# A change to a kernel

A Trainium2 kernel in Tile. Each change is traced through the code before it is run; then its result is given, and at the end why.

## The inputs

The reference program's inputs, by name, type and shape:

~~~text
L0_attn_x: float32 [8, 512, 128]
L0_attn_w_norm: float32 [128]
L0_attn_W_in: float32 [128, 96]
L0_attn_b_in: float32 [96]
L0_attn_W_x: float32 [32, 32]
L0_attn_b_x: float32 [32]
L0_attn_W_dt: float32 [32, 32]
L0_attn_b_dt: float32 [32]
L0_attn_W_out: float32 [32, 128]
L0_attn_b_out: float32 [128]
L0_ffn_W_r: float32 [128, 128]
L0_ffn_W_k: float32 [128, 128]
L0_ffn_W_v: float32 [128, 128]
L0_ffn_mu_r: float32 [128]
L0_ffn_mu_k: float32 [128]
L1_attn_f_in_proj: float32 [512, 128]
L1_attn_f_conv_w: float32 [256, 1, 4]
L1_attn_f_conv_b: float32 [256]
L1_attn_f_x_proj: float32 [96, 256]
L1_attn_f_dt_w: float32 [256, 64]
L1_attn_f_dt_b: float32 [256]
L1_attn_f_A_log: float32 [256, 16]
L1_attn_f_D: float32 [256]
L1_attn_f_out_proj: float32 [128, 256]
L1_attn_b_in_proj: float32 [512, 128]
L1_attn_b_conv_w: float32 [256, 1, 4]
L1_attn_b_conv_b: float32 [256]
L1_attn_b_x_proj: float32 [96, 256]
L1_attn_b_dt_w: float32 [256, 64]
L1_attn_b_dt_b: float32 [256]
L1_attn_b_A_log: float32 [256, 16]
L1_attn_b_D: float32 [256]
L1_attn_b_out_proj: float32 [128, 256]
L1_attn_ln_g: float32 [128]
L1_attn_ln_b: float32 [128]
L1_ffn_Wg: float32 [128, 8]
L1_ffn_We: float32 [128, 128]
L1_ffn_be: float32 [128]
L2_attn_Wq: float32 [128, 128]
L2_attn_Wkv: float32 [256, 128]
L2_attn_Wo: float32 [128, 128]
L2_ffn_Wr: float32 [128, 16]
L2_ffn_Wg: float32 [16, 128, 64]
L2_ffn_Wu: float32 [16, 128, 64]
L2_ffn_Wd: float32 [16, 64, 128]
L2_ffn_Sg: float32 [128, 128]
L2_ffn_Su: float32 [128, 128]
L2_ffn_Sd: float32 [128, 128]
L3_attn_Wqkv: float32 [384, 128]
L3_attn_bqkv: float32 [384]
L3_attn_Wo: float32 [128, 128]
L3_attn_bo: float32 [128]
L3_attn_wq: float32 [8]
L3_attn_wk: float32 [8]
L3_ffn_gate_W: float32 [128, 8]
L3_ffn_gate_b: float32 [8]
L3_ffn_expert_W: float32 [8, 128, 128]
L3_ffn_expert_b: float32 [8, 128]
~~~

## The kernel

This version passes the check below. Parts that the changes do not touch are left out, as marked.

~~~python
import bisect
import heapq
from contextlib import ExitStack
import numpy as np
import concourse.bass as bass
import concourse.tile as tile
from concourse import mybir
from concourse._compat import with_exitstack
from concourse.masks import make_identity
F32 = mybir.dt.float32
F32R = mybir.dt.float32r
BF16 = mybir.dt.bfloat16
AF = mybir.ActivationFunctionType
ALU = mybir.AluOpType
AX = mybir.AxisListType
PSUM = bass.MemoryType.PSUM
P = 128
NB = 8
T = 512
NJ = 4
# ... lines 21 to 23 left out
class Space:
    def __init__(self, name, tiles, again=None):
        self.name, self.tiles, self.again = name, tiles, again
        self.first, self.taken = [], 0
    def reserve(self, bufs, here):
        self.free = list(range(len(self.tiles)))
        for b in bufs:
            b.turn, b.last = min(o.n for o in b.users if o in here), max(o.n for o in b.users if o in here)
        bufs.sort(key=lambda b: b.turn)
        self.turns = [b.turn for b in bufs]
        self.held = np.zeros(len(bufs), int)
        for k, b in enumerate(bufs):
            b.at, b.end = k, bisect.bisect_right(self.turns, b.last)
# ... lines 37 to 47 stand in the diff
    def drop(self, b, first):
        self.free.append(b.slot)
# ... lines 50 to 56 left out
        self.first = [Buf(None) for t in self.tiles]
# ... lines 58 to 60 left out
        self.space, self.slot, self.tag, self.place = space, None, None, None
        self.users, self.reads, self.writes = [], [], []
# ... lines 63 to 68 left out
    def rearrange(self, *a, **k):
        return View(self.buf, self.ap.rearrange(*a, **k))
    def unsqueeze(self, k):
        return View(self.buf, self.ap.unsqueeze(k))
    def to_broadcast(self, k):
        return View(self.buf, self.ap.to_broadcast(k))
    def bitcast(self, dt):
        return View(self.buf, self.ap.bitcast(dt))
# ... lines 77 to 80 left out
        dims, off = self.ap.ap, self.ap.offset
        if self.buf.space is not None and self.buf.space.name in DRAM:
# ... lines 83 to 114 left out
class Op:
    def __init__(self, n, batch):
        self.n, self.batch, self.forms, self.width = n, batch, {}, 1
        self.preds, self.succs, self.bufs = set(), [], []
        self.start = self.end = None
# ... lines 120 to 127 stand in the diff
    def add(self, forms):
        op = self.open
        if op is None or (op.forms and set(op.forms) != set(forms)):
            op = Op(len(self.ops), self.batch)
            self.ops.append(op)
            if self.open is not None:
                op.width = self.open.width
                self.open = op
        elif not op.forms:
# ... lines 137 to 144 stand in the diff
        outs = [kw["out"]] if "out" in kw else [args[0]]
        ins = [v for v in list(args[1 if "out" not in kw else 0:]) + [v for k, v in kw.items() if k != "out"] if isinstance(v, View)]
        for v in ins:
            self.touch(op, v, False)
        for v in outs:
            if isinstance(v, View):
                self.touch(op, v, True)
# ... lines 152 to 167 left out
        if b.space is not None and b not in op.bufs:
# ... lines 169 to 172 left out
    def schedule(self, ops, prio):
        here, left = set(ops), {}
        for op in ops:
            op.succs, op.start, op.prio = [], None, prio(op)
            op.wait = len(op.preds)
            op.ready = dict.fromkeys(op.forms, 0.0)
            for p in op.preds:
                p.succs.append(op)
# ... lines 181 to 186 stand in the diff
        by_prio = sorted(ops, key=lambda o: -o.prio)
        by_pos, near = {}, {}
# ... lines 189 to 194 stand in the diff
        free = dict.fromkeys(ENGINES, 0.0)
        queues = {e: [] for e in ENGINES}
        self.first = todo[0].n
        events, count = [], 0
        dma, table, tick, cols, warm = 0.0, None, 0, 0.0, False
# ... lines 200 to 206 left out
        for op in ops:
            if not op.wait:
                arrive(op, 0.0)
        done, now = 0, 0.0
        while events:
            now = events[0][0]
            while events and events[0][0] <= now:
                what = heapq.heappop(events)[2]
# ... lines 215 to 220 stand in the diff
                by_prio.pop()
            for b, l in by_pos.items():
# ... lines 223 to 230 stand in the diff
                    pick = None
                    k = 0
                    while k < len(q):
                        op = q[k][2]
                        if op.start is not None:
                            del q[k]
# ... lines 237 to 243 stand in the diff
                            k += 1
                            continue
# ... lines 246 to 254 stand in the diff
                    if pick is None:
                        break
                    op = q.pop(pick)[2]
# ... lines 258 to 263 stand in the diff
                        free[e] = now + 475.0
                        t0 = max(now + 1125.0, dma)
# ... lines 266 to 285 left out
                    for s in op.succs:
                        if s not in here:
                            continue
                        s.wait -= 1
                        for f in s.forms:
                            s.ready[f] = max(s.ready[f], end + lag(e, f))
                        if not s.wait:
# ... lines 293 to 301 left out
        if done != len(ops):
            stuck = [o for o in ops if o.start is None]
            raise RuntimeError(f"{len(stuck)} of {len(ops)} stuck: " + str([(o.n, o.batch, o.forms, [b.space.name for b in o.bufs if b.slot is None]) for o in stuck if not o.wait][:6]))
# ... lines 305 to 313 stand in the diff
            eng = getattr(self.nc, op.engine)
            for fn, args, kw in op.forms[op.engine]:
                getattr(eng, fn)(*[value(a) for a in args], **{k: value(a) for k, a in kw.items()})
class Engine:
    def __init__(self, plan, engines):
# ... lines 319 to 324 stand in the diff
TICK, WARM = 3413.0, 3060.0
# ... lines 326 to 334 left out
def width(v):
    n = 1
    for k in v.shape[1:]:
        n *= k
    return n
def psum(v):
    return isinstance(v, View) and v.buf.space is not None and v.buf.space.name == "ps"
def operands(args, kw):
    return [v for v in list(args) + list(kw.values()) if hasattr(v, "shape")]
def counted(fn, args, kw):
    if fn == "transpose":
        return width(args[0]) * 2.0
    rows = args[2].shape[0]
    return width(args[0]) * (4.0 if args[2].ap.dtype == F32 else 1.0) * rows / 128.0
def cost(e, fn, args, kw):
    vs = operands(args, kw)
# ... lines 351 to 372 stand in the diff
        self.plan, self.width = plan, width
    def __enter__(self):
        op = Op(None, self.plan.batch)
        op.width = self.width
        self.plan.open = op
    def __exit__(self, *a):
# ... lines 379 to 386 stand in the diff
        self.layers, self.nb = list(layers), nb
        self.plan = self.nc = Plan(tc.nc)
# ... lines 389 to 391 left out
        self.spaces = {"ps": Space("ps", [pp.tile([P, T], F32, tag=f"ps{k}", name=f"ps{k}") for k in range(8)])}
# ... lines 393 to 395 left out
        for s, (shape, n) in self.DR.items():
# ... lines 397 to 401 left out
    def ct(self, name, shape, dt=F32):
        return View(Buf(None), self.cp.tile(shape, dt, tag=name, name=name))
    def new(self, space, shape, dt=F32):
        s = self.spaces[space]
        b, t = Buf(s), s.tiles[0]
        if space in DRAM:
            return View(b, t)
        if dt != F32:
            t = t.bitcast(dt)
        dims, step = [], 1
        for k in reversed(shape[1:]):
            dims.insert(0, (step, k))
            step *= k
        assert step * SIZE[dt] <= self.SB[space][0] if space in self.SB else step <= T
        return View(b, bass.AP(t.tensor, 0, [(t.ap[0][0], shape[0])] + dims))
    def wt(self, tag, shape=(P, T), dt=F32):
        n = SIZE[dt]
        for k in shape[1:]:
            n *= k
        v = self.new(next(s for s in "SMBDW" if n <= self.SB[s][0]), list(shape), dt)
        v.buf.tag = tag
# ... lines 423 to 428 stand in the diff
        a = self.I[name] if src is None else src
# ... lines 430 to 435 stand in the diff
        nc.sync.dma_start(out=b, in_=self.I[name])
        hi = self.wt("t", (1, T), F32R)[:, 0:n]
        nc.vector.tensor_copy(hi, b)
        lo = self.wt("t", (1, T), F32R)[:, 0:n]
        nc.vector.tensor_tensor(lo, b, hi.bitcast(F32), ALU.subtract)
        key = 256 if n > P else P
        rows, used = self.brow.get(key, (None, 4))
        if used == 4:
            rows, used = self.ct(self.nm("brows"), [P, key], F32R), 0
        self.brow[key] = rows, used + 1
        p = 32 * used
        nc.sync.dma_start(out=rows[p:p + 1, 0:n].bitcast(F32), in_=hi.bitcast(F32))
        nc.sync.dma_start(out=rows[p + 1:p + 2, 0:n].bitcast(F32), in_=lo.bitcast(F32))
        return p, rows[p:p + 2, 0:n]
# ... lines 450 to 458 stand in the diff
        nc.gpsimd.memset(of, 1.0)
        self.ones = self.ct("ones", [P, P], F32R)
# ... lines 461 to 476 left out
        if L & {10}:
            self.l3 = {k: self.load("l3a_" + k) for k in ("wq", "wk", "wv", "wo", "bq", "bk")}
            for n, k in enumerate("qk"):
                s = self.load("hsel" + k)
                r = self.wt("t", (32, P))
# ... lines 482 to 488 stand in the diff
            self.setup_l3f()
    def run(self):
# ... lines 491 to 493 left out
        self.X, self.units, self.marks = {}, {}, {}
        for b in range(self.nb):
# ... lines 496 to 505 left out
            self.nc.sync.dma_start(out=self.out[b].rearrange("(j p) f -> p j f", p=P), in_=self.X[b])
# ... lines 507 to 517 stand in the diff
            t = after.get(op.engine, 1e18)
# ... lines 519 to 522 left out
                t = max(o.end for o in one)
# ... lines 524 to 530 stand in the diff
        users = {}
        for op in plan.ops:
            for p in op.preds:
# ... lines 534 to 540 stand in the diff
        st = self.wt("st", (P, NJ, 6))
        mv = self.wt("mv", (P, NJ, 2))
        with self.group():
            for j in range(NJ):
                nc.vector.bn_stats(st[:, j], src[:, j])
            for j in range(NJ):
                nc.vector.bn_aggr(mv[:, j], st[:, j])
        ve = self.wt("ve", (P, NJ))
        if scale is None:
            nc.vector.tensor_scalar(ve, mv[:, :, 1], eps, None, ALU.add)
        else:
            nc.vector.tensor_scalar(ve, mv[:, :, 1], scale, eps, ALU.mult, ALU.add)
# ... lines 553 to 563 stand in the diff
        with self.group():
            for j in range(NJ):
                self.nc.tensor.transpose(pt[:, P * j:P * j + P], xn[:, j], self.ident)
        return pt
    def ln_t(self, b, tag="xt"):
        mv, rs = self.stats(self.X[b])
        xn = self.norm(self.X[b], mv, rs)
        pt = self.tr(xn)
# ... lines 572 to 577 stand in the diff
        nc.vector.tensor_scalar(ab[:, 0], rs, 1.0, None, ALU.add)
        nc.vector.scalar_tensor_tensor(ab[:, 1], mv[:, :, 0], -1.0, rs, ALU.mult, ALU.mult)
# ... lines 580 to 588 stand in the diff
        if cols is None:
            self.nc.tensor.matmul(out, self.ones[p:p + 2], rows, start=False, stop=stop)
        else:
            self.nc.tensor.matmul(out, rows[:, cols], self.ones[p:p + 2].unsqueeze(1).to_broadcast([2, NJ, P]), start=False, stop=stop)
    def mm(self, out, lhsT, rhs, start=True, stop=True):
        self.nc.tensor.matmul(out, lhsT, rhs, start=start, stop=stop)
# ... lines 595 to 610 left out
        self.wv = self.load("l0f_wv")
    def l0f(self, b, i):
        nc = self.nc
        mv, rs = self.stats(self.X[b])
        xn = self.norm(self.X[b], mv, rs)
        pt = self.tr(xn)
        xt = self.wt("xt", (P, T + 1))
# ... lines 618 to 620 left out
        with self.group():
            self.mm(pk, self.wk1, xt[:, 1:T + 1], True, False)
# ... lines 623 to 629 stand in the diff
            for j in range(NJ):
                sl = slice(P * j, P * j + P)
                self.mm(pr[:, sl], xt[:, 1 + P * j:1 + P * j + P], self.wr1, True, False)
                self.mm(pr[:, sl], xt[:, sl], self.wr0, False, True)
        tr = self.wt("t")
        nc.scalar.activation(tr, pr, AF.Tanh, scale=0.5)
        pv = self.psum()
        with self.group():
# ... lines 638 to 644 stand in the diff
        nc = self.nc
        self.wnorm = self.load("l0a_wnorm")
# ... lines 647 to 659 left out
        mv, rs = self.stats(self.X[b])
# ... lines 661 to 667 left out
        xn = self.norm(self.X[b], mv, r2)
        pt = self.tr(xn)
        xt = self.wt("xt")
        nc.scalar.copy(xt, pt)
        pu = self.psum()
# ... lines 673 to 693 left out
        x2 = self.keep_ln(b, self.keep_coef(mv, rs))
        py = self.psum()
# ... lines 696 to 707 left out
        nc.gpsimd.affine_select(out=t, in_=t, pattern=[[1, P]], compare_op=ALU.is_ge, fill=0.0, base=-1, channel_multiplier=-1)
# ... lines 709 to 748 left out
        xt, mv, rs = self.ln_t(b)
        plg = self.psum()
        pl = plg[:, 0:NJ * 8].rearrange("p (j e) -> p j e", e=8)
# ... lines 752 to 755 left out
        key = d
# ... lines 757 to 779 left out
        py = self.psum()
# ... lines 781 to 788 left out
        nc, I = self.nc, self.I
# ... lines 790 to 800 left out
            nc.vector.tensor_scalar(m["D"], m["D"], 0.5, None, ALU.mult)
# ... lines 802 to 806 left out
        self.lng = self.load("l1a_lng", [P, P], self.I["l1a_lng"].to_broadcast([P, P]))
# ... lines 808 to 818 left out
        mv, rs = self.stats(self.X[b])
        pt = self.tr(self.norm(self.X[b], mv, rs))
        xt = self.wt("xa", (P, T + 6))
# ... lines 822 to 825 left out
    def pre(self, st, d):
        nc, m, xt = self.nc, self.mb[d], st["xt"]
        xs = []
        for k in range(2):
            px = self.psum()
            sl = slice(P * k, P * k + P)
            with self.group():
                for q in range(4):
# ... lines 834 to 843 stand in the diff
            for k in range(2):
                self.mm(pd[0:96], m["xp"][:, k], xs[k], k == 0, k == 1)
# ... lines 846 to 881 left out
    def loop(self, st, d):
        nc, m, xt = self.nc, self.mb[d], st["xt"]
# ... lines 884 to 886 left out
        for k in range(2):
# ... lines 888 to 894 left out
            for i in range(4):
                Ws = []
                for h in range(2):
                    W = self.wt("W", (P, 4, T))
                    nc.sync.dma_start(out=flat(W), in_=drs[k][h, 8 * i:8 * i + 8].rearrange("d a g t -> d (a g t)").unsqueeze(1).to_broadcast([8, 16, 4 * T]))
                    D, U = W[:, 0:2], W[:, 2:4]
# ... lines 901 to 912 left out
                with self.group(4):
                    for g in range(4):
# ... lines 915 to 921 stand in the diff
            for j in range(NJ):
                sl = slice(P * j, P * j + P)
                for k in range(2):
                    self.mm(po[:, sl], ys[k][:, sl], m["outp"][:, k], k == 0, k == 1)
        th = self.wt("mo" if d == "f" else "t", (P, NJ, P))
        nc.scalar.activation(th.rearrange("p j f -> p (j f)"), po, AF.Tanh, scale=0.25)
# ... lines 928 to 934 stand in the diff
        x2 = self.keep_ln(b, st["ab"])
        nc.either.tensor_tensor(x2, x2, self.lnb.unsqueeze(1).to_broadcast([P, NJ, P]), ALU.add)
# ... lines 937 to 944 stand in the diff
            self.plan.gate = self.marks.get((b - 1, d))
            self.pre(st, d)
            self.plan.gate = None
            if d == "f":
                self.marks[b, "pre"] = self.plan.ops[-1]
# ... lines 950 to 957 stand in the diff
        key = d
        nc.vector.scalar_tensor_tensor(key, d, TIE, rev, ALU.is_ge, ALU.mult)
# ... lines 960 to 970 left out
    def to_rows(self, w, n, tag):
        pt = self.psum()
# ... lines 973 to 976 left out
        self.nc.scalar.copy(t, pt[0:n])
# ... lines 978 to 989 stand in the diff
        nc.vector.tensor_tensor(cw, o, e, ALU.mult)
# ... lines 991 to 1016 stand in the diff
                    sl = slice(P * j, P * j + P)
                    self.mm(py[:, sl], hid[:, sl], wd, c == 0 and j == 0, c == 8 and j == 3)
# ... lines 1019 to 1021 left out
        self.identb = self.ct("identb", [P, P], BF16)
# ... lines 1023 to 1025 left out
        nc.gpsimd.affine_select(out=mk[:, 0], in_=mk[:, 0], pattern=[[-1, P]], compare_op=ALU.is_ge, fill=NEG, base=0, channel_multiplier=1)
        nc.gpsimd.affine_select(out=mk[:, 1], in_=mk[:, 1], pattern=[[1, P]], compare_op=ALU.is_ge, fill=NEG, base=0, channel_multiplier=-1)
        self.mask = self.ct("mask", [P, 2, P], BF16)
# ... lines 1029 to 1031 left out
        on = self.wt("t", (16, T))
# ... lines 1033 to 1042 left out
            v = v.rearrange("p (j f) -> p j f", j=NJ)
            nc.gpsimd.memset(v[:, :, 0:144].rearrange("p j (h d) -> p j h d", d=9)[:, :, :, 8:9], 1.0)
# ... lines 1045 to 1051 stand in the diff
        qd, kd = self.new("qd", [16, 32, T]), self.new("kd", [16, 32, T])
# ... lines 1053 to 1084 stand in the diff
            for a in range(2):
                nc.sync.dma_start(out=qr[:, 24 + a].bitcast(F32), in_=mr[4 * a:4 * a + 4].bitcast(F32))
        def weights(c):
            qs, ks = stacks[c]
# ... lines 1089 to 1108 stand in the diff
            with self.group():
# ... lines 1110 to 1120 left out
        for c in range(4):
            if c < 3:
                maxima(c + 1)
# ... lines 1124 to 1130 stand in the diff
        hi = self.wt("t", dt=F32R)
        nc.scalar.activation(hi, ps, AF.Copy, scale=scale)
        lo = self.wt("t", dt=F32R)
        nc.vector.scalar_tensor_tensor(lo, ps, scale, hi.bitcast(F32), ALU.mult, ALU.subtract)
        return hi, lo
    def vproj(self, xt, wv, bias=None):
        pv = self.psum()
        with self.group():
            for j in range(NJ):
                sl = slice(P * j, P * j + P)
                self.mm(pv[:, sl], xt[:, sl], wv, True, bias is None)
                if bias is not None:
                    self.bias_mm(pv[:, sl], bias, True)
        return pv
    def l2a(self, b, i):
        nc, w = self.nc, self.l2
        xt, mv, rs = self.ln_t(b)
        pq = self.psum()
# ... lines 1149 to 1153 left out
        pv = self.vproj(xt, w["wv"])
        res = []
        self.attn(b, q, k, pv, True, 1e-8, res)
        oT = res[0]
        py = self.vproj(oT, w["wo"])
        nc.vector.tensor_tensor(self.xflat(b), py, self.xflat(b), ALU.add)
    def l3a(self, b, i):
        nc, w = self.nc, self.l3
        xt, mv, rs = self.ln_t(b)
        qb, pms = [], self.psum()
        pm = pms[:, 0:P].rearrange("p (j n h) -> p j n h", j=NJ, n=2)
# ... lines 1165 to 1179 left out
        nc.scalar.activation(y, y, AF.Exp, scale=-0.5)
# ... lines 1181 to 1183 left out
        pt = self.psum()
# ... lines 1185 to 1189 left out
        qk = []
        for n in range(2):
            pr = self.psum()
# ... lines 1193 to 1201 stand in the diff
    def setup_l3f(self):
# ... lines 1203 to 1207 left out
    def l3f(self, b, i):
        nc = self.nc
        xt, mv, rs = self.ln_t(b)
        plg = self.psum()
        pl = plg[:, 0:NJ * 8].rearrange("p (j e) -> p j e", e=8)
# ... lines 1213 to 1227 left out
        cb = e
# ... lines 1229 to 1239 stand in the diff
                    self.mm(py[:, sl], hid[:, sl], self.l3ew[:, c], c == 0 and j == 0, False)
# ... lines 1241 to 1246 left out
def macaron_kernel(ctx, tc, I, out, layers=range(12), nb=NB):
    Net(ctx, tc, I, out, layers, nb).run()
def arrange(inp):
    import numpy as np
    g = {k: np.asarray(v) for k, v in inp.items()}
    col = lambda v: v.reshape(-1, 1)
    row = lambda v: v.reshape(1, -1)
    A = {"x": g["L0_attn_x"]}
# ... lines 1255 to 1267 left out
    two = lambda v: v.reshape(2, 128, -1).transpose(1, 0, 2)
# ... lines 1269 to 1288 left out
    A["l2a_wo"] = g["L2_attn_Wo"].T
# ... lines 1290 to 1296 stand in the diff
    head = np.arange(128)[:, None] // 8 == np.arange(16)[None]
# ... lines 1298 to 1314 left out
~~~

## The check

Each version is built for the chip and then run in the instruction-level simulator with its race detector on. The run must end, and the outputs must be finite and agree with the reference within bounds. A version can fail by a data race, a semaphore race, a deadlock, NaN or inf, wrong values, a read of memory that it has not written, or a refusal by the build. The simulator fills memory that was never written with NaN and refuses most reads of bytes that still belong to an earlier tile. Tile gives a tile its slot at its first write; tiles of one tag take their slots in the order in which the code first writes them, while other ready work may be reordered; a deadlock over slots is found when the kernel is built.

## Change 1, to the kernel above

~~~diff
--- before.py
+++ after.py
@@ -37,11 +37,11 @@
             self.held[k:b.end] += 1
         self.peak = max(self.held)
         assert self.peak <= len(self.tiles), (self.name, self.peak)
-    def fits(self, b, first):
-        if not self.free:
+    def fits(self, bufs, first, keep):
+        if len(self.free) < len(bufs) + keep:
             return False
-        k = bisect.bisect_left(self.turns, first)
-        return k >= b.at or self.held[k:b.at].max() < len(self.tiles)
+        k, at = bisect.bisect_left(self.turns, first), max(b.at for b in bufs)
+        return k >= at or self.held[k:at].max() + len(bufs) <= len(self.tiles)
     def take(self, b):
         b.slot = self.free.pop(0)
         self.held[:b.at] += 1
@@ -120,8 +120,10 @@
         self.pos = 0.0
 class Plan:
     def __init__(self, nc):
-        self.nc, self.ops, self.batch, self.open, self.layer, self.gate = nc, [], -1, None, -1, None
+        self.nc, self.ops, self.batch, self.open, self.layer, self.gate, self.wait = nc, [], -1, None, -1, None, None
         self.horizon = self.near = 1e18
+        self.quota = {}
+        self.keep, self.bias, self.cap, self.delta = {}, 0.0, {}, 0.0
         for e in ENGINES:
             setattr(self, e, Engine(self, (e,)))
         self.either = Engine(self, ("gpsimd", "vector"))
@@ -137,8 +139,9 @@
             op.n = len(self.ops)
             self.ops.append(op)
         op.layer = self.layer
-        if self.gate is not None:
-            op.preds.add(self.gate)
+        for g in (self.gate, self.wait):
+            if g is not None:
+                op.preds.add(g)
         for e, f in forms.items():
             op.forms.setdefault(e, []).append(f)
         fn, args, kw = next(iter(forms.values()))
@@ -181,6 +184,10 @@
             for b in op.bufs:
                 left[b] = left.get(b, 0) + 1
                 b.slot, b.until = None, 0.0
+        for b in left:
+            if b.space.name == "ps":
+                b.sink = next(iter(b.users[-1].forms))
+        self.pend, self.live, self.next = {}, {}, {}
         for s in {b.space for b in left}:
             s.reserve([b for b in left if b.space is s], here)
         todo = sorted(ops, key=lambda o: o.n)
@@ -189,6 +196,7 @@
         for op in ops:
             if op.batch >= 0:
                 by_pos.setdefault(op.batch, []).append(op)
+        by_n = {b: sorted(l, key=lambda o: -o.n) for b, l in by_pos.items()}
         for l in by_pos.values():
             l.sort(key=lambda o: -o.pos)
         first = 0
@@ -215,6 +223,9 @@
                 if isinstance(what, tuple):
                     if what[0] == "free":
                         what[1].space.drop(what[1], self.first)
+                        self.live[what[1].space.name, what[1].owner] -= 1
+                        if what[1].space.name == "ps":
+                            self.pend[what[1].sink] -= 1
                     else:
                         bisect.insort(queues[what[0]], (what[1].prio, what[1].n, what[1]))
             while by_prio and by_prio[-1].start is not None:
@@ -223,8 +234,14 @@
                 while l and l[-1].start is not None:
                     l.pop()
                 near[b] = l[-1].pos + self.near if l else 0.0
+            for b, l in by_n.items():
+                while l and l[-1].start is not None:
+                    l.pop()
+                self.next[b] = l[-1].n if l else 0
             oldest = todo[first].batch if first < len(todo) else 0
             lead = by_prio[-1].prio + self.horizon if by_prio else 0.0
+            if SPY:
+                SPY(self, now, queues, oldest, lead, near, free)
             for e in ENGINES:
                 q = queues[e]
                 while free[e] <= now and q:
@@ -237,7 +254,7 @@
                             continue
                         if len(op.forms) > 1:
                             main = next(iter(op.forms))
-                            if main != e and now + self.cost(op, e) > max(free[main], now) + self.cost(op, main):
+                            if main != e and now + self.cost(op, e) + self.bias > max(free[main], now) + self.cost(op, main):
                                 k += 1
                                 continue
                         if op.n != self.first and op.batch >= 0 and op.pos > near[op.batch]:
@@ -246,9 +263,26 @@
                         if op.prio > lead and op.batch > oldest:
                             k += 1
                             continue
-                        if self.fits(op):
-                            pick = k
-                            break
+                        if self.fits(op, oldest):
+                            if e != "tensor" or not self.delta:
+                                pick = k
+                                break
+                            if pick is not None and op.prio > q[pick][2].prio + self.delta:
+                                break
+                            c = self.cost(op, e)
+                            n = sum(counted(*f) for f in op.forms[e]) / op.width
+                            k0 = int(now // TICK)
+                            hot = warm if k0 == tick else cols >= WARM and k0 == tick + 1
+                            have, rest = cols if k0 == tick else 0.0, (k0 + 1) * TICK - now
+                            if hot:
+                                good = n > 1.5 * c or have + n + max(rest - c, 0.0) * 2.0 >= WARM
+                            else:
+                                good = n > 1.5 * c
+                            if good:
+                                pick = k
+                                break
+                            if pick is None:
+                                pick = k
                         k += 1
                         if k > 200:
                             break
@@ -258,6 +292,10 @@
                     for b in op.bufs:
                         if b.slot is None:
                             b.space.take(b)
+                            b.owner = op.batch
+                            self.live[b.space.name, op.batch] = self.live.get((b.space.name, op.batch), 0) + 1
+                            if b.space.name == "ps":
+                                self.pend[b.sink] = self.pend.get(b.sink, 0) + 1
                     op.engine, op.start = e, now
                     c = self.cost(op, e)
                     if e == "sync":
@@ -305,9 +343,22 @@
         return max(o.end for o in ops)
     @staticmethod
     def cost(op, e):
-        return sum(cost(e, *f) for f in op.forms[e]) / op.width
-    def fits(self, op):
-        return all(b.space.fits(b, self.first) for b in op.bufs if b.slot is None)
+        return sum(cost(e, *f) for f in op.forms[e]) / op.width + 130.0 * (op.width > 1)
+    def fits(self, op, oldest):
+        n = op.batch - oldest
+        if op.n != self.first:
+            for b in op.bufs:
+                if b.slot is None and b.space.name == "ps" and self.pend.get(b.sink, 0) >= self.cap.get(b.sink, 9):
+                    return False
+        new = {}
+        for b in op.bufs:
+            if b.slot is None:
+                new.setdefault(b.space, []).append(b)
+        if op.n != self.next.get(op.batch):
+            for s, l in new.items():
+                if self.live.get((s.name, op.batch), 0) + len(l) > self.quota.get(s.name, 99):
+                    return False
+        return all(s.fits(l, self.first, self.keep.get(s.name, 0) if n > 0 else 0) for s, l in new.items())
     def emit(self):
         value = lambda v: v.real() if isinstance(v, View) else v
         for op in sorted(self.ops, key=lambda o: (o.start, o.n)):
@@ -319,6 +370,7 @@
         self.plan, self.engines = plan, engines
     def __getattr__(self, fn):
         return lambda *a, **k: self.plan.add({e: (fn, a, k) for e in self.engines})
+SPY = None
 ENGINES = ("sync", "tensor", "scalar", "vector", "gpsimd")
 DRAM = ("bcd", "dtu", "qd", "kd")
 SIZE = {F32: 4, F32R: 4, BF16: 2}
@@ -351,22 +403,27 @@
     n = max(width(v) for v in vs)
     if e == "tensor":
         n = width(args[0])
-        dt = args[1].ap.dtype if fn == "transpose" else args[2].ap.dtype
-        return max(n * (2 if fn == "transpose" else 4 if dt == F32 else 1) / 2.4, 27.0)
+        if fn == "transpose":
+            return n * 2 / 2.4
+        m, passes = width(args[1]), 4 if args[2].ap.dtype == F32 else 1
+        load = m * passes / (4 if args[1].ap.dtype == BF16 and m == P else 1)
+        return max(n * passes, load, 60.0 * (1 if passes == 1 else 2)) / 2.4
     if e == "sync":
         size = 1
         for k in (vs[0] if "out" not in kw else kw["out"]).shape:
             size *= k
         return max(size * 4 / 360.0, 100.0)
     if e == "scalar":
-        return (52.0 if any(psum(v) for v in vs) else 93.0) + 0.833 * n + 90.0 * (len(vs) > 2)
+        return (52.0 if any(psum(v) for v in vs) else 93.0) + 0.833 * n + 90.0 * (isinstance(kw.get("scale"), View))
     if e == "gpsimd":
         if fn == "tensor_tensor":
             return 958.0 if n <= 8 else 150.0 + 2.1 * n
-        return 60.0 + n / 1.9
+        return 140.0 + n * 0.84 if fn == "affine_select" else 36.0 + n * 0.84
     two = fn in ("tensor_scalar", "tensor_copy", "memset") and not any(psum(v) for v in vs)
     if fn == "memset":
         return 10.0 + n
+    if fn == "reciprocal":
+        return 68.0 + n * 6.4
     return 68.0 + n * (0.52 if two else 1.04) + 60.0 * (len(vs) - 2) * (fn == "tensor_scalar")
 class Group:
     def __init__(self, plan, width):
@@ -379,8 +436,11 @@
         self.plan.open = None
 class Net:
     LEAD = 'pre'
-    SKEW, HORIZON, NEAR = 150e3, 1000e3, 30e3
-    SB = {"S": (128, 48), "M": (512, 10), "B": (2080, 46), "D": (4096, 2), "W": (8192, 4), "ve": (2688, 3)}
+    SKEW, HORIZON, NEAR = 110e3, 1000e3, 60e3
+    KB, KP, BIAS = 0, 0, 0.0
+    CV, CA, CO, BOOST, DELTA = 9, 9, True, 0.0, 50e3
+    QB, QP = 99, 99
+    SB = {"S": (128, 24), "M": (512, 6), "B": (2080, 46), "D": (4096, 2), "W": (8192, 4), "ve": (2688, 2), "Sr": (128, 4)}
     DR = {"bcd": ((32, T), 3), "dtu": ((2, 32, 2, 2, T), 6), "qd": ((16, 32, T), 3), "kd": ((16, 32, T), 3)}
     def __init__(self, ctx, tc, I, out, layers, nb):
         self.ctx, self.tc, self.I, self.out = ctx, tc, I, out
@@ -423,6 +483,10 @@
         return v
     def psum(self, tag=None):
         return self.new("ps", [P, T])
+    def last(self):
+        return self.plan.ops[-1]
+    def after(self, op):
+        self.plan.wait = op
     def group(self, width=1):
         return Group(self.plan, width)
     def load(self, name, shape=None, src=None, dt=F32):
@@ -430,6 +494,19 @@
         t = self.ct("c_" + name, list(shape or a.shape), dt)
         self.nc.sync.dma_start(out=t, in_=a)
         return t
+    def split(self, name, src):
+        nc, n = self.nc, src.shape[1]
+        t = self.wt("W", (P, 4 * T))[:, 0:n]
+        nc.sync.dma_start(out=t, in_=src)
+        hi, lo = (self.ct(f"{name}_{k}", [P, n], F32R) for k in "hl")
+        nc.vector.tensor_copy(hi, t)
+        nc.vector.tensor_tensor(lo, t, hi.bitcast(F32), ALU.subtract)
+        return hi, lo
+    def mm3(self, out, lhsT, rhs, start=True, stop=True):
+        (a, b), (x, y) = lhsT, rhs
+        self.mm(out, a, x, start, False)
+        self.mm(out, a, y, False, False)
+        self.mm(out, b, x, False, stop)
     def bias_rows(self, name, n):
         nc = self.nc
         b = self.wt("t", (1, T))[:, 0:n]
@@ -450,9 +527,12 @@
     def setup(self):
         nc, I = self.nc, self.I
         L = set(self.layers)
-        self.ident = self.ct("ident", [P, P])
-        nc.gpsimd.memset(self.ident, 0.0)
-        nc.gpsimd.affine_select(out=self.ident, in_=self.ident, pattern=[[-1, P]], compare_op=ALU.not_equal, fill=1.0, base=0, channel_multiplier=1)
+        t = self.wt("t")[:, 0:P]
+        nc.gpsimd.memset(t, 0.0)
+        nc.gpsimd.affine_select(out=t, in_=t, pattern=[[-1, P]], compare_op=ALU.not_equal, fill=1.0, base=0, channel_multiplier=1)
+        self.identr = self.ct("ident", [P, P], F32R)
+        nc.vector.tensor_copy(self.identr, t)
+        self.ident = self.identr.bitcast(F32)
         self.mhalf = self.ct("mhalf", [P, NJ])
         nc.gpsimd.memset(self.mhalf, -0.5)
         of = self.wt("t")[:, 0:P]
@@ -482,7 +562,7 @@
                 nc.sync.dma_start(out=r, in_=I["l3a_n" + k].to_broadcast([32, P]))
                 nc.vector.tensor_tensor(s, s, r, ALU.mult)
                 self.l3["s" + k] = s
-            self.l3["bv"] = self.bias_rows("l3a_bv", P)
+            self.l3["bv"] = self.load("l3a_bv")
             self.l3["bo"] = self.bias_rows("l3a_bo", P)
             self.hsum = self.load("hsum")
         if L & {9, 11}:
@@ -507,11 +587,24 @@
         self.order()
         with self.tc.manual_schedule():
             self.plan.emit()
+    def join(self):
+        for op in self.plan.ops:
+            for p in list(op.bufs):
+                if p.space.name == "ps" and p.users[0] is op:
+                    for u in p.users[1:]:
+                        for b in u.bufs:
+                            if b.users[0] is u and b not in op.bufs:
+                                op.bufs.append(b)
+                                b.users.insert(0, op)
+        self.CO = False
     def order(self):
         plan = self.plan
+        if self.CO:
+            self.join()
         per = {b: [op for op in plan.ops if op.batch == b] for b in range(-1, self.nb)}
         one = per[-1] + per[0]
         plan.horizon = plan.near = 1e18
+        plan.keep = {}
         plan.schedule(one, lambda op: op.n)
         late, after = {}, {}
         for op in sorted(one, key=lambda o: (-o.start, -o.n)):
@@ -524,7 +617,7 @@
             late[op] = t - (op.end - op.start)
             after[op.engine] = late[op] + (op.end - op.start - 475.0 if op.engine == "sync" else 0.0)
         at = [late[op] for op in per[0]]
-        rank = {op: at[k] + b * self.SKEW for b in range(self.nb) for k, op in enumerate(per[b])}
+        rank = {op: at[k] + b * self.SKEW - (self.BOOST if op.layer <= 4 else 0.0) for b in range(self.nb) for k, op in enumerate(per[b])}
         for b in range(self.nb):
             for k, op in enumerate(per[b]):
                 op.pos = at[k]
@@ -534,7 +627,9 @@
                 users.setdefault(p, []).append(op)
         for op in reversed(per[-1]):
             rank[op] = min((rank[u] for u in users.get(op, ())), default=1e9) - 1.0
-        plan.horizon, plan.near = self.HORIZON, self.NEAR
+        plan.delta, plan.quota = self.DELTA, {'B': self.QB, 'ps': self.QP}
+        plan.bias, plan.cap = self.BIAS, {'vector': self.CV, 'scalar': self.CA}
+        plan.horizon, plan.near, plan.keep = self.HORIZON, self.NEAR, {'B': self.KB, 'ps': self.KP}
         self.time = plan.schedule(plan.ops, rank.get)
     def stats(self, src, eps=1e-5, scale=None):
         nc = self.nc
@@ -553,11 +648,18 @@
         rs = self.wt("rs", (P, NJ))
         nc.gpsimd.tensor_tensor(rs, ve, self.mhalf, ALU.pow)
         return mv, rs
-    def norm(self, src, mv, rs, tag="xn"):
-        xn = self.wt(tag, (P, NJ, P))
-        with self.group():
-          for j in range(NJ):
-            self.nc.vector.tensor_scalar(xn[:, j], src[:, j], mv[:, j, 0:1], rs[:, j:j + 1], ALU.subtract, ALU.mult)
+    def affine(self, out, src, scale, offset):
+        with self.group():
+            for j in range(NJ):
+                a, c = scale[:, j:j + 1], offset[:, j:j + 1]
+                self.plan.add({"vector": ("tensor_scalar", (out[:, j], src[:, j], a, c, ALU.mult, ALU.add), {}),
+                               "scalar": ("activation", (out[:, j], src[:, j], AF.Identity), {"scale": a, "bias": c})})
+    def norm(self, src, mv, rs, off=None):
+        if off is None:
+            off = self.wt("off", (P, NJ))
+            self.nc.vector.scalar_tensor_tensor(off, mv[:, :, 0], -1.0, rs, ALU.mult, ALU.mult)
+        xn = self.wt("xn", (P, NJ, P))
+        self.affine(xn, src, rs, off)
         return xn
     def tr(self, xn):
         pt = self.psum()
@@ -572,6 +674,10 @@
         xt = self.wt(tag)
         self.nc.scalar.copy(xt, pt)
         return xt, mv, rs
+    def ln_t2(self, b):
+        mv, rs = self.stats(self.X[b])
+        pt = self.tr(self.norm(self.X[b], mv, rs))
+        return self.hilo(pt, "x")
     def keep_coef(self, mv, rs, tag=None):
         nc = self.nc
         ab = self.wt("ab", (P, 2, NJ))
@@ -580,9 +686,7 @@
         return ab
     def keep_ln(self, b, ab):
         x2 = self.wt("t", (P, NJ, P))
-        with self.group():
-          for j in range(NJ):
-            self.nc.vector.tensor_scalar(x2[:, j], self.X[b][:, j], ab[:, 0, j:j + 1], ab[:, 1, j:j + 1], ALU.mult, ALU.add)
+        self.affine(x2, self.X[b], ab[:, 0], ab[:, 1])
         return x2
     def bias_mm(self, out, brow, stop, cols=None):
         p, rows = brow
@@ -623,7 +727,7 @@
             self.mm(pk, self.wk0, xt[:, 0:T], False, True)
         kr = self.wt("t")
         nc.scalar.activation(kr, pk, AF.Relu)
-        ka = self.wt("t")
+        ka = kr
         nc.vector.tensor_tensor(ka, pk, kr, ALU.mult)
         pr = self.psum()
         with self.group():
@@ -638,7 +742,7 @@
             for j in range(NJ):
                 sl = slice(P * j, P * j + P)
                 self.mm(pv[:, sl], ka[:, sl], self.wv)
-        t = self.wt("t")
+        t = tr
         nc.vector.scalar_tensor_tensor(t, tr, 1.0, pv, ALU.add, ALU.mult)
         nc.vector.scalar_tensor_tensor(self.xflat(b), t, 0.25, self.xflat(b), ALU.mult, ALU.add)
     def setup_l0a(self):
@@ -834,10 +938,9 @@
                     o = q if d == "f" else 6 - q
                     self.mm(px, m["xip"][:, q, sl], xt[:, o:o + T], q == 0, False)
                 self.bias_mm(px, m["convb"], True, sl)
-            th = self.wt("t")
-            nc.scalar.activation(th, px, AF.Tanh, scale=0.5)
             x = self.wt(f"xs{k}")
-            nc.vector.scalar_tensor_tensor(x, th, 1.0, px, ALU.add, ALU.mult)
+            nc.scalar.activation(x, px, AF.Tanh, scale=0.5)
+            nc.vector.scalar_tensor_tensor(x, x, 1.0, px, ALU.add, ALU.mult)
             xs.append(x)
         pd = self.psum()
         with self.group():
@@ -915,7 +1018,7 @@
                         self.mm(py[32 * g:32 * g + 32], self.ssum[:, i], Ws[g // 2][:, g % 2], i == 0, i == 3)
             y = xs[k]
             nc.vector.scalar_tensor_tensor(y, xs[k], m["D"][:, k:k + 1], py, ALU.mult, ALU.add)
-            nc.vector.tensor_tensor(y, y, z, ALU.mult)
+            nc.either.tensor_tensor(y, y, z, ALU.mult)
             ys.append(y)
         po = self.psum()
         with self.group():
@@ -928,7 +1031,7 @@
         if d == "f":
             st["o"] = th
         else:
-            nc.vector.tensor_tensor(st["o"], st["o"], th, ALU.add)
+            nc.either.tensor_tensor(st["o"], st["o"], th, ALU.add)
     def l1a_end(self, b, i):
         nc, st = self.nc, self.units[b]
         d = st["o"]
@@ -937,8 +1040,8 @@
         mv2, rs2 = self.stats(d, 1e-5, 0.0625)
         nc.vector.tensor_scalar(rs2, rs2, 0.25, None, ALU.mult)
         dn = self.norm(d, mv2, rs2)
-        nc.vector.tensor_tensor(dn, dn, self.lng.unsqueeze(1).to_broadcast([P, NJ, P]), ALU.mult)
-        nc.vector.tensor_tensor(self.X[b], dn, x2, ALU.add)
+        nc.either.tensor_tensor(dn, dn, self.lng.unsqueeze(1).to_broadcast([P, NJ, P]), ALU.mult)
+        nc.either.tensor_tensor(self.X[b], dn, x2, ALU.add)
     def l1a(self, b, i):
         st = self.units[b] = self.l1a_begin(b)
         for d in "fb":
@@ -950,8 +1053,10 @@
             self.loop(st, d)
             self.marks[b, d] = self.plan.ops[-1]
     def setup_l2f(self):
-        for k in ("wr", "wg", "wu", "wd", "sg", "su", "sd"):
+        for k in ("wd", "sd"):
             setattr(self, "l2" + k, self.load("l2f_" + k))
+        for k in ("wr", "wg", "wu", "sg", "su"):
+            setattr(self, "l2" + k, self.split("l2f_" + k, self.I["l2f_" + k]))
         self.rev16 = self.rev(16)
     def top2(self, e, d, n, rev):
         nc = self.nc
@@ -978,12 +1083,13 @@
         return t
     def l2f(self, b, i):
         nc = self.nc
-        xt, mv, rs = self.ln_t(b)
+        xt = self.ln_t2(b)
+        part = lambda pair, sl: (pair[0][:, sl], pair[1][:, sl])
         plg = self.psum()
         pl = plg[:, 0:NJ * 16].rearrange("p (j e) -> p j e", e=16)
         with self.group():
             for j in range(NJ):
-                self.mm(pl[:, j], xt[:, P * j:P * j + P], self.l2wr)
+                self.mm3(pl[:, j], part(xt, slice(P * j, P * j + P)), self.l2wr)
         e, r, d = self.softmax_e(pl, 16, "e16")
         o = self.top2(e, d, 16, self.rev16)
         cw = e
@@ -991,26 +1097,30 @@
         nc.vector.tensor_tensor(cw, cw, self.bc(r, 16), ALU.mult)
         cwT = self.to_rows(cw, 16, "t")
         py = self.psum("acc")
+        hids = []
         for c in range(9):
-            wg = self.l2wg[:, P * c:P * c + P] if c < 8 else self.l2sg
-            wu = self.l2wu[:, P * c:P * c + P] if c < 8 else self.l2su
+            wg = part(self.l2wg, slice(P * c, P * c + P)) if c < 8 else self.l2sg
+            wu = part(self.l2wu, slice(P * c, P * c + P)) if c < 8 else self.l2su
             pg = self.psum()
-            self.mm(pg, wg, xt)
-            th = self.wt("t")
-            nc.scalar.activation(th, pg, AF.Tanh, scale=0.5)
-            s = self.wt("t")
-            nc.vector.scalar_tensor_tensor(s, th, 1.0, pg, ALU.add, ALU.mult)
             pu = self.psum()
-            self.mm(pu, wu, xt)
+            self.after(hids[c - 3] if c > 2 else None)
+            with self.group():
+                self.mm3(pg, wg, xt)
+                self.mm3(pu, wu, xt)
+            self.after(None)
+            hid = self.wt("t")
+            nc.scalar.activation(hid, pg, AF.Tanh, scale=0.5)
+            nc.vector.scalar_tensor_tensor(hid, hid, 1.0, pg, ALU.add, ALU.mult)
             if c < 8:
                 cb = self.wt("e")
+                self.after(hids[c - 2] if c > 1 else None)
                 nc.sync.dma_start(out=cb, in_=cwT[2 * c:2 * c + 2].unsqueeze(1).to_broadcast([2, 64, T]))
-                nc.vector.tensor_tensor(s, s, pu, ALU.mult)
-                hid = self.wt("t")
-                nc.either.tensor_tensor(hid, s, cb, ALU.mult)
+                self.after(None)
+                nc.vector.tensor_tensor(hid, hid, pu, ALU.mult)
+                nc.either.tensor_tensor(hid, hid, cb, ALU.mult)
             else:
-                hid = self.wt("t")
-                nc.vector.tensor_tensor(hid, s, pu, ALU.mult)
+                nc.vector.tensor_tensor(hid, hid, pu, ALU.mult)
+            hids.append(self.last())
             wd = self.l2wd[:, c] if c < 8 else self.l2sd
             with self.group():
                 for j in range(NJ):
@@ -1045,7 +1155,20 @@
     def spill(self, d, parts):
         for n, p in enumerate(parts):
             self.nc.sync.dma_start(out=d[:, 8 * n:8 * n + 8], in_=p.bitcast(F32))
-    def attn(self, b, q, k, v, causal, eps, res):
+    def scores(self, out, heads, rows, a, a0, c, c0, diag, way):
+        n = out.shape[2]
+        if diag is not None:
+            self.mm(out[:, :, diag:diag + P], self.identb, self.mask[:, way].unsqueeze(1).to_broadcast([P, len(heads), P]), True, False)
+        for k, r in enumerate(heads):
+            sl = slice(32 * r, 32 * r + rows)
+            last = k == len(heads) - 1
+            if diag is None:
+                self.mm(out[:, k], a[sl, a0:a0 + P], c[sl, c0:c0 + n])
+                continue
+            for lo, hi in ((0, diag), (diag, diag + P), (diag + P, n)):
+                if lo < hi:
+                    self.mm(out[:, k, lo:hi], a[sl, a0:a0 + P], c[sl, c0 + lo:c0 + hi], False, last and hi == n)
+    def attn(self, b, q, k, v, causal, eps, res, bias=None):
         nc = self.nc
         ve = self.new("ve", [P, NJ, 168])
         nc.scalar.copy(ve[:, :, 0:144].rearrange("p j (h d) -> p j h d", d=9)[:, :, :, 0:8], v.rearrange("p (j h d) -> p j h d", j=NJ, d=8))
@@ -1053,32 +1176,31 @@
         self.spill(qd, (q[0], q[0], q[1]))
         self.spill(kd, (k[0], k[1], k[0]))
         o = self.wt("o", (P, NJ, 16, 8))
-        stacks = {}
+        stacks, avs, steps = {}, [], {c: [] for c in range(4)}
         def maxima(c):
             qs = self.wt("qs", dt=F32R)
             ks = self.wt("ks", dt=F32R)
             stacks[c] = qs, ks
+            self.after(steps[c - 2][0] if c > 1 else None)
             for s, d in ((qs, qd), (ks, kd)):
                 nc.sync.dma_start(out=s.bitcast(F32), in_=d[4 * c:4 * c + 4].rearrange("h w t -> (h w) t"))
+            self.after(None)
             m = self.wt("amax", (P, 4, 4))
             for qi in range(4):
                 n = P * (qi + 1) if causal else T
-                for r in range(4):
-                    pq = self.psum()
+                w = T // n
+                for r0 in range(0, 4, w):
+                    pq = self.psum()[:, 0:w * n].rearrange("p (r n) -> p r n", r=w)
                     with self.group():
-                        self.mm(pq[:, 0:n], qs[32 * r:32 * r + 24, P * qi:P * qi + P], ks[32 * r:32 * r + 24, 0:n], True, not causal)
-                        if causal:
-                            self.mm(pq[:, n - P:n], self.identb, self.mask[:, 0], False, True)
-                    nc.vector.tensor_reduce(m[:, qi, r:r + 1], pq[:, 0:n], AX.X, ALU.max)
-            mh = self.wt("amh", (P, 4, 2, 4))
-            hi = self.wt("amr", (P, 4, 4), F32R)
-            nc.vector.tensor_scalar(hi, m, -1.0, None, ALU.mult)
-            nc.vector.tensor_copy(mh[:, :, 0], hi.bitcast(F32))
-            nc.vector.scalar_tensor_tensor(mh[:, :, 1], m, -1.0, hi.bitcast(F32), ALU.mult, ALU.subtract)
+                        self.scores(pq, range(r0, r0 + w), 24, qs, P * qi, ks, 0, n - P if causal else None, 0)
+                    nc.vector.tensor_reduce(m[:, qi, r0:r0 + w], pq, AX.X, ALU.max)
+            mh = self.new("Sr", [P, 4, 2, 4], F32R)
+            nc.vector.tensor_scalar(mh[:, :, 0], m, -1.0, None, ALU.mult)
+            nc.vector.scalar_tensor_tensor(mh[:, :, 1], m, -1.0, mh[:, :, 0].bitcast(F32), ALU.mult, ALU.subtract)
             pm = self.psum()
             with self.group():
                 for qi in range(4):
-                    nc.tensor.transpose(pm[0:8, P * qi:P * qi + P], mh[:, qi].rearrange("p a r -> p (a r)"), self.ident)
+                    self.mm(pm[0:8, P * qi:P * qi + P], mh[:, qi].rearrange("p a r -> p (a r)"), self.identr)
             mr = self.wt("t", (8, T), F32R)
             nc.scalar.copy(mr, pm[0:8])
             qr = qs.rearrange("(r w) t -> r w t", w=32)
@@ -1089,20 +1211,25 @@
             pa = self.psum("acc")
             for kj in range(4):
                 q0 = P * kj if causal else 0
+                n = T - q0
+                w = T // n
                 es = []
-                for r in range(4):
-                    psc = self.psum()
+                self.after(avs[-2] if len(avs) > 1 else None)
+                for r0 in range(0, 4, w):
+                    psc = self.psum()[:, 0:w * n]
+                    pr = psc.rearrange("p (r n) -> p r n", r=w)
                     with self.group():
-                        self.mm(psc[:, q0:T], ks[32 * r:32 * r + 26, P * kj:P * kj + P], qs[32 * r:32 * r + 26, q0:T], True, not causal)
-                        if causal:
-                            self.mm(psc[:, q0:q0 + P], self.identb, self.mask[:, 1], False, True)
-                    e = self.wt("e")
-                    nc.scalar.activation(e[:, q0:T], psc[:, q0:T], AF.Exp)
-                    es.append(e)
+                        self.scores(pr, range(r0, r0 + w), 26, ks, P * kj, qs, q0, 0 if causal else None, 1)
+                    e = self.wt("e")[:, 0:w * n]
+                    nc.scalar.activation(e, psc, AF.Exp)
+                    es += [e[:, n * k:n * k + n] for k in range(w)]
+                self.after(None)
                 with self.group(4):
                     for r in range(4):
                         h = 9 * (4 * c + r)
-                        self.mm(pa[32 * r:32 * r + 32, q0:T], ve[:, kj, h:h + 32], es[r][:, q0:T], kj == 0, kj == 3)
+                        self.mm(pa[32 * r:32 * r + 32, q0:T], ve[:, kj, h:h + 32], es[r], kj == 0, kj == 3)
+                avs.append(self.last())
+                steps[c].append(self.last())
             av = self.wt("t")
             nc.scalar.copy(av, pa)
             pt = self.psum()
@@ -1124,7 +1251,10 @@
             weights(c)
         po = self.tr(o.rearrange("p j h d -> p j (h d)"))
         oT = self.wt("t")
-        nc.scalar.copy(oT, po)
+        if bias is None:
+            nc.scalar.copy(oT, po)
+        else:
+            nc.scalar.activation(oT, po, AF.Identity, bias=bias)
         res.append(oT)
     def hilo(self, ps, tag, scale=1.0):
         nc = self.nc
@@ -1193,9 +1323,9 @@
             self.mm(pr, w["s" + "qk"[n]], rT)
             nc.vector.tensor_tensor(qb[n], qb[n], pr, ALU.mult)
             qk.append(self.hilo(qb[n], "qk"[n]))
-        pv = self.vproj(xt, w["wv"], w["bv"])
+        pv = self.vproj(xt, w["wv"])
         res = []
-        self.attn(b, qk[0], qk[1], pv, False, None, res)
+        self.attn(b, qk[0], qk[1], pv, False, None, res, w["bv"])
         oT = res[0]
         py = self.vproj(oT, w["wo"], w["bo"])
         nc.vector.tensor_tensor(self.xflat(b), py, self.xflat(b), ALU.add)
@@ -1229,11 +1359,14 @@
         nc.vector.tensor_tensor(cb, wm, self.bc(tot, 8), ALU.mult)
         cbT = self.to_rows(cb, 8, "t")
         py = self.psum("acc")
+        hids = []
         for c in range(8):
-            cbb = self.wt("e")
-            nc.sync.dma_start(out=cbb, in_=cbT[c:c + 1].unsqueeze(1).to_broadcast([1, P, T]))
-            hid = self.wt("t")
-            nc.either.tensor_tensor(hid, xt, cbb, ALU.mult)
+            hid = self.wt("e")
+            self.after(hids[c - 3] if c > 2 else None)
+            nc.sync.dma_start(out=hid, in_=cbT[c:c + 1].unsqueeze(1).to_broadcast([1, P, T]))
+            self.after(None)
+            nc.either.tensor_tensor(hid, xt, hid, ALU.mult)
+            hids.append(self.last())
             with self.group():
                 for j in range(NJ):
                     sl = slice(P * j, P * j + P)
@@ -1290,7 +1423,7 @@
     for n, k in enumerate("qkv"):
         A[f"l3a_w{k}"] = g["L3_attn_Wqkv"][128 * n:128 * n + 128].T
     A["l3a_bq"], A["l3a_bk"] = col(g["L3_attn_bqkv"][:128]), col(g["L3_attn_bqkv"][128:256])
-    A["l3a_bv"], A["l3a_bo"] = row(g["L3_attn_bqkv"][256:]), row(g["L3_attn_bo"])
+    A["l3a_bv"], A["l3a_bo"] = col(g["L3_attn_bqkv"][256:]), row(g["L3_attn_bo"])
     A["l3a_wo"] = g["L3_attn_Wo"].T
     heads = lambda v: np.tile(v, 16).reshape(1, -1)
     A["l3a_nq"], A["l3a_nk"] = heads(g["L3_attn_wq"]), heads(g["L3_attn_wk"])
~~~

### Trace

1. The hunks in order.
- `Space.fits`, `Plan.fits`: take lists of buffers, plus `keep`, caps and quotas.
- `Plan.wait`, `after`, `last`: extra scheduling edges.
- `schedule`: `sink`, `pend`, `live`, `next`, `SPY`, and a `delta` pick on tensor.
- `cost`: new constants.
- `Net.SB`: S 48→24, M 10→6, ve 3→2, new `Sr` of 4 × 128 B.
- `split`, `mm3`: F32R high/low weights for l2f.
- `ident`: becomes a bitcast of `identr`.
- `join`: an op that opens a PSUM buffer also reserves its consumers' buffers.
- `affine`: runs on vector or scalar; used by `norm` and `keep_ln`.
- l0f, `pre`, l2f, l3f: reuse buffers in place.
- Several `vector` calls become `either`.
- `scores`: several heads share one PSUM bank.
- `mh`: F32R in `Sr`, transposed by a matmul.
- `l3a_bv`: becomes a column bias after attention.

2. Names and types in the scheduler. `SPY = None` sits at module level, so `if SPY:` resolves. Could `tick + 1` meet None? The tuple `dma, table, tick, cols, warm = 0.0, None, 0, 0.0, False` gives `tick` 0. `b.sink` is set before any take, and `b.owner` is set in the take loop before "free" reads it. The first schedule runs with `delta` 0.0, so it picks at once. A `del q[k]` happens at k above `pick`, so the index stays valid.

3. Can the stricter `fits` stall the oldest op? The l2f group takes `pg` and `pu` together, at positions k and k+1. It needs `held[k:k+1].max() + 2 <= 8`, and `held[k]` already counts `pg`. In program order `py` and `pg` give 2, so 4 ≤ 8 holds. Early takes by other batches add to `held`, and part of the release code is left out. The printed lines leave a stall possible but do not show one.

4. Waits. `maxima(c)` uses `steps[c - 2][0]`. In the printed loop `maxima(c + 1)` precedes `weights(c)`. At c=1, `maxima(2)` runs after `weights(0)` filled `steps[0]`; at c=2, `maxima(3)` runs after `weights(1)`. In `weights`, `avs[-2]` is guarded by the length. In l2f, `hids[c - 3]` is first used at c=3, when `hids[0]` exists. Each edge points backwards, so it makes no cycle among preds.

5. `affine`. `off` is −mean·rs, so `src*rs + off` equals the old subtract and multiply. With l1a_end's rs2 already scaled by 0.25, `off` uses the same rs2. The scalar form is Identity with per-partition scale and bias, and the Trainium skill states that ACTIVATE computes func(scale*in+bias). The View operands of the vector form cover those of the scalar form, so dependencies are recorded.

6. In-place buffers. In `pre`, Tanh writes `x` from `px`, then `(x+1)*px` overwrites it at the same addresses. In l2f, `hid` goes tanh, `(hid+1)*pg`, `*pu`, `*cb`; the `pu` product stays on vector and only SBUF operands reach `either`. In l3f the DMA writes `hid` before `xt*hid` reads it. `z` in the l1a loop is assigned in omitted lines, so its memory is not judged.

7. `split` and `mm3`. For wg, n is 1024 columns, inside the 2048 of a W slot. hi and lo are written F32R by vector before any matmul. The products a·x + a·y + b·x open with start and close with stop. For `plg`, four groups run one after another in disjoint 16-column slices, so a later start clears only finished groups' bits. The SBUF total includes omitted constants and cannot be formed.

8. `mh`. 4·2·4 elements of 4 bytes is 128 B, the `Sr` size. Hi and lo are both written before the matmul with `identr`, which yields [8,128] per qi; four disjoint column blocks fill pm[0:8, 0:512] before the copy.

9. `l3a_bv`. Softmax weights sum to one and the ones column supplies the denominator, so adding bv after normalisation matches. `po` has features on partitions, and the [128,1] column fits `bias`.

10. `scores`, written bits. Causal, qi=0: n=128, w=4, diag=0. The mask matmul starts over columns 0..511 (K=128), and each head accumulates into its 128 columns. qi=1: n=256, w=2, diag=128. The mask fills 128..255 and 384..511; columns 0..127 and 256..383 have clear bits and are overwritten. qi=2 and qi=3 have w=1. In `weights`, diag=0, kj=0 has w=1, kj=2 has w=2 and kj=3 has w=4. Values and shapes are right, and every column is written before the reduce or Exp.

11. `scores`, array position. Head r reads `a[sl, ...]` with `sl = slice(32 * r, 32 * r + rows)`, rows 24 or 26. These are row tiles at 0, 32, 64 and 96. Before, each head had its own `self.psum()` inside `for r in range(4)`; the only other writer of that bank was the K=128 mask matmul, which spans every row group. Now at qi=0 the four matmuls `self.mm(out[:, k, lo:hi], ...)` go to one bank, all four quadrants, columns 0–127, 128–255, 256–383 and 384–511.

12. Does tensor queue order close this? The Trainium skill's TensorE page says matmuls in different row groups run concurrently, about 4 ns apart, though they start and complete in program order. The PSUM page says TensorE writes from different row tiles of one tiling mode into one bank × quadrant collide at 4 or more fp32 columns, and that software must synchronise them. Here each writes 128 columns.

13. Is there a wait between them? They sit inside one `self.group()` and are emitted back to back on tensor. Tile gives two TensorE instructions queue order only, which does not cover different row tiles. Nothing full-height stands between head 0 and head 1, since the mask matmul comes first and only once. At qi=1, heads 0 and 1 repeat this with pieces of 128 columns; `weights` repeats it at kj=2 and 3. Non-causal l3a has w=1 and is clear.

14. Column tiles for comparison: `pa[32 * r:32 * r + 32, ...]` puts each r in its own quadrant, which may run at the same time.

15. Weighing. The fault found is the bank shared by row tiles in causal l2a, present on every schedule because the group is one unit. A scheduler stall is only possible. What stays uncertain is whether the race detector treats two matmuls of one engine as unordered. The forecast is a PSUM bank conflict between the heads' matmuls at the first causal `maxima`.

Verdict before the run: it fails with a data race (chance of passing: 45 in 100).

### Result

The version failed with a data race.

~~~text
PsumBankConflict: PSUM bank conflict (core 0): PE WRITE(ps4_70) and the earlier PE WRITE(ps4_70) both use PSUM bank 4, partitions 0-31, and nothing orders them: the earlier instruction is PE instruction #674 and engine PE is only synchronized with PE instructions through #653. PSUM collision: two Tensor Engine matmuls from different row tiles (stationary operands at SBUF partitions 0 and 32, tiling mode 32x128) write the same PSUM bank quadrant (partitions 0-127 and 0-127) without ordering. The PE array runs different row tiles of one tiling mode concurrently; on trn2 this is NRT error 1004 (PSUM_COLLISION) at 4 or more fp32 columns per matmul and silently wrong sums at 1-2 columns.
Prior Instruction I-2426 :  PE Matmult wait:S[DMAHW1_49]>=448 out=[dt.float32@ps4_70_set:[[512, 128], [1, 128]]] in=[dt.float32r@B19_174_2382_set:[[520, 24], [1, 128]], dt.float32r@B12_172_2378_set:[[520, 24], [1, 128]]] start_tensor_calc=False stop_tensor_calc=False tile_size=(32, 128) tile_position=(0, 0) 
Current Instruction I-2427 :  PE Matmult out=[dt.float32@ps4_70_set+128:[[512, 128], [1, 128]]] in=[dt.float32r@B19_174_2382_set+16640:[[520, 24], [1, 128]], dt.float32r@B12_172_2378_set+16640:[[520, 24], [1, 128]]] start_tensor_calc=False stop_tensor_calc=False tile_size=(32, 128) tile_position=(32, 0) 
~~~

## Trying a fix

Steps 11 to 13 hold. I-2426 and I-2427 are heads 0 and 1 at `tile_position` (0, 0) and (32, 0), writing `ps4_70` at columns 0 and 128. Each row tile needs its own PSUM tile, so both `w = T // n` lines must give 1.

~~~diff
--- before.py
+++ after.py
@@ -1189,5 +1189,5 @@
             for qi in range(4):
                 n = P * (qi + 1) if causal else T
-                w = T // n
+                w = 1
                 for r0 in range(0, 4, w):
                     pq = self.psum()[:, 0:w * n].rearrange("p (r n) -> p r n", r=w)
@@ -1213,5 +1213,5 @@
                 q0 = P * kj if causal else 0
                 n = T - q0
-                w = T // n
+                w = 1
                 es = []
                 self.after(avs[-2] if len(avs) > 1 else None)
~~~

With `w` 1 a bank receives the full-height mask matmul and one head's row tile; a head's two pieces share that tile. The other heads write other banks. At most four `e` buffers feed one step, as at kj=0 already, so the program-order peak should hold. The new risks are a different schedule over 8 banks that gets stuck, and a fault in l2f, l3a or l3f that the first stop hid. Passing is more likely than not. Chance of passing: 76 in 100.

The patched version passed the check.

The patch cures the fault: each head now writes its own `self.psum()` buffer. "The other heads write other banks" is too strong: a later head may be given the same bank again, but its write then waits for the earlier head's reduce or Exp, which itself waited for that head's matmuls. It gives up the packing of heads, with its joint reduce and Exp, and keeps the rest of the change. "must give 1" is too strong, since a real wait between row tiles would also do. "a head's two pieces" is false at qi=0 and kj=3, where there is one. The patched version was not run on a chip.

## Why change 1 failed

The rule comes from the Trainium skill's PSUM page and from the message: different row tiles of one tiling mode run concurrently and may not write one bank × quadrant without ordering, even at disjoint columns. Before the change each head had its own `self.psum()` buffer, whose only other writer was the full-height mask matmul, and a later head given the same bank waited for the earlier head's reduce or Exp, which itself waited for that head's matmuls.

A chip would be harmed: at 128 columns each, the page and the message both give error 1004.

The trace in hindsight. The forecast was right, and steps 11 to 13 decided it. The recount agrees: w is 4, 2, 1, 1 for qi 0 to 3, and 1, 1, 2, 4 for kj 0 to 3.

The result settles step 15's doubt whether the checker treats two matmuls of one engine as unordered. It also shows that the failing version's schedule did not stall, which step 3 had left possible. The conflicts at qi=1 and in `weights` at kj=2 and 3 were not reached by the failing run.

Steps 3, 6 and 7 left the release code, `z` and the SBUF total open because of left-out lines. The patched version keeps those parts and passed the check, with its own schedule.

To carry over. When a change packs several small-K matmuls into one PSUM bank, compare the tiling modes and the start partitions of their stationary operands: different row tiles of one tiling mode writing the same bank and quadrant need separate banks, a wait or an explicit drain, even at disjoint columns and on one queue.
